# Graph transformer layer: linear attention, edge aggregation and routed expert feed-forward

A Trainium2 kernel in raw Bass, and a series of changes to it. Each change is traced through the code, then its result is given.

Five instruction streams (SP, ACT, Pool, DVE and PE) run one layer over 1250 tokens, held as T = 10 tiles of 128 rows, and are ordered by counted semaphores alone. PE writes projections, attention products and transposes into PSUM banks, while ACT and DVE empty the banks and hand them back through `q_free`, `mm_free` and `tr_free`. The edge aggregation walks groups of G = 4 edge chunks: Pool gathers source rows into `ring`, DVE builds one-hot matrices in `hot`, and PE accumulates their products in one PSUM bank. Tokens are then sorted into expert blocks of 192, at most 14, and a loop over pairs of blocks loads weights into two halves of `ffw`, gathers rows into `xg`, runs both expert matmuls and scatters `yo` to `out`.

## The inputs

The reference program's inputs, by name, type and shape:

~~~text
x: float32 [1250, 512]
src: int32 [20000]
dst: int32 [20000]
edge_weight: float32 [20000]
L0_gnn_W: float32 [512, 512]
L0_gnn_b: float32 [512]
L0_mix_Wq: float32 [512, 512]
L0_mix_bq: float32 [512]
L0_mix_Wk: float32 [512, 512]
L0_mix_bk: float32 [512]
L0_mix_Wv: float32 [512, 512]
L0_mix_bv: float32 [512]
L0_mix_Wo: float32 [512, 512]
L0_mix_bo: float32 [512]
L0_ffn_W1: float32 [8, 512, 1024]
L0_ffn_b1: float32 [8, 1024]
L0_ffn_W2: float32 [8, 1024, 512]
L0_ffn_b2: float32 [8, 512]
L0_ffn_Wg: float32 [512, 8]
L0_ffn_bg: float32 [8]
~~~

## The kernel

This version passes the check below. Parts that the changes do not touch are left out, as marked.

~~~python
from contextlib import ExitStack
import concourse.bass as bass
from concourse import mybir
F32 = mybir.dt.float32
I32 = mybir.dt.int32
U32 = mybir.dt.uint32
ALU = mybir.AluOpType
ACT = mybir.ActivationFunctionType
AX_X = mybir.AxisListType.X
P = 128
N = 1250
D = 512
HEAD = 64
E = 20000
NE = 8
H = 2 * D
T = -(-N // P)
LAST = N - (T - 1) * P
KC = D // P
HC = H // P
NP = T * P
EC = 160
G = 4
DG = 8
BLK = 192
B2ND = BLK - P
BLOCKS = (N + NE * (BLK - 1)) // BLK
PAIRS = BLOCKS // 2
WROW = KC * H + HC * D + HC + KC
EPS = 1e-5
QG = KC * 3
VW = P + 2
assert G == KC and EC * P >= E + 3 * P and EC % (2 * DG) == 0 and BLOCKS % 2 == 0
def n_blocks():
    return [(0, 512), (512, 512), (1024, NP - 1024)]
def transformer_layer(nc, x, src, dst, ew, wq, wk, wv, wo, wg_nn, bq, brow, gate_w, gate_b, experts, out):
    scaled_rows = nc.dram_tensor("scaled_rows", [NP, D], F32)
    token_rows = nc.dram_tensor("token_rows", [NP, 2 * D], F32)
    slot_tokens = nc.dram_tensor("slot_tokens", [BLK * BLOCKS, 1], I32)
    with ExitStack() as ctx:
        def sb(name, shape, dt=F32):
            return ctx.enter_context(nc.sbuf_tensor(name, shape, dt))
        def sem(name):
            return ctx.enter_context(nc.semaphore(name))
# ... lines 45 to 155 left out
        ps = ctx.enter_context(nc.psum_tensor("ps", [P, 8, 512], F32))
        TRB, PRB = (0, 1), (2, 3, 4, 5)
# ... lines 158 to 194 left out
        NB = n_blocks()
# ... lines 196 to 210 left out
        def _(sp):
            for t in range(T - 1):
                sp.dma_start(xres[:, t, :], x[t * P:(t + 1) * P, :]).then_inc(x_in[t], 16)
            sp.wait_ge(x_pad_set, 1)
            sp.dma_start(xres[0:LAST, T - 1, :], x[(T - 1) * P:N, :]).then_inc(x_in[T - 1], 16)
            sp.dma_start(wk_sb, wk).then_inc(wk_in, 16)
            sp.dma_start(wv_sb, wv).then_inc(wv_in, 16)
            sp.wait_ge(mm_free, T)
            sp.dma_start(brow_sb[:, 0, :], brow[3:4, :].to_broadcast([P, D])).then_inc(bo_in, 16)
            sp.wait_ge(late_free, 1)
            sp.dma_start(w_sb, wg_nn).then_inc(wwo_in, 16)
            sp.dma_start(wo_sb, wo).then_inc(wwo_in, 16)
            for t in range(T):
                sp.wait_ge(scaled_ready, t + 1)
                sp.dma_start(scaled_rows[t * P:(t + 1) * P, :], ring[:, t % G, :]).then_inc(scaled_out[t % G], 16)
            for t in range(T):
                sp.wait_ge(rows2_ready, t + 1)
                sp.dma_start(token_rows[t * P:(t + 1) * P, :], rows2[:, t % 2, :]).then_inc(rows2_out[t % 2], 16)
            sp.wait_ge(plan_ready, 1)
            sp.wait_ge(mm_done, len(groups))
            blocks = sp.value_load(plan[0:1, BLOCKS:BLOCKS + 1], min_val=1, max_val=BLOCKS)
            e0 = sp.value_load(plan[0:1, 0:1], min_val=0, max_val=NE - 1)
            sp.dma_start(ffw[:, 0, :], experts[bass.ds(e0, 1), :, :].rearrange("a p n -> p (a n)")).then_inc(w_in[0], 16)
            e1 = sp.value_load(plan[0:1, 1:2], min_val=0, max_val=NE - 1)
            sp.dma_start(ffw[:, 1, :], experts[bass.ds(e1, 1), :, :].rearrange("a p n -> p (a n)")).then_inc(w_in[1], 16)
            with sp.Fori(0, PAIRS - 1) as q:
                for b in range(2):
                    with sp.If(q * 2 + (2 + b) < blocks):
                        sp.wait_ge(y_ready, q * (2 * KC) + (b + 1) * KC)
                        e = sp.value_load(plan[0:1, bass.ds(q * 2 + (2 + b), 1)], min_val=0, max_val=NE - 1)
                        sp.dma_start(ffw[:, b, :], experts[bass.ds(e, 1), :, :].rearrange("a p n -> p (a n)")).then_inc(w_in[b], 16)
        @block.scalar
        def _(act):
            act.dma_start(dst_sb[:, :], dst).then_inc(edges_in, 16)
            act.dma_start(edge[:, 1, :], ew).then_inc(edges_in, 16)
            act.dma_start(src_sb[:, :], src).then_inc(edges_in, 16)
            act.dma_start(wq_sb, wq).then_inc(wq_in, 16)
            act.dma_start(bq_sb[:, :], bq).then_inc(small_in, 16)
            for n in range(3):
                act.dma_start(brow_sb[:, n, :], brow[n:n + 1, :].to_broadcast([P, D])).then_inc(small_in, 16)
            act.dma_start(gw_sb[:, :, :], gate_w).then_inc(small_in, 16)
            act.dma_start(gb_sb[:, :], gate_b.to_broadcast([P, NE])).then_inc(small_in, 16)
            def empty_turn(kind, t, to):
                n = turn_no[(kind, t)]
                act.wait_ge(tr_done, n + 1)
                nc.scalar.activation(to, ps[:, TRB[n % 2], :].rearrange("p (c n) -> p c n", c=KC), ACT.Copy).then_inc(tr_free, 1)
            act.wait_ge(var_ready, 1)
            nc.scalar.activation(std[:, :], veps[:, :], ACT.Sqrt).then_inc(std_ready, 1)
            for t in range(T):
                empty_turn("xn", t, xnT[:, :, t * P:(t + 1) * P])
            act.wait_ge(small_in, 16 * 6)
            def q_bias(n):
                m, cols = n // 3, NB[n % 3][1]
                act.wait_ge(mm_done, n + 1)
                if n >= 2:
                    act.wait_ge(elu_done, n - 1)
                nc.scalar.activation(biased[:, n % 2, 0:cols], ps[:, PRB[n % 4], 0:cols], ACT.Identity,
                                     bias=bq_sb[:, m:m + 1]).then_inc(q_free, 1)
            def exp_low(n):
                cols = NB[n % 3][1] if n < QG else D
                act.wait_ge(low_ready, n + 1)
                if n >= 2:
                    act.wait_ge(elu_done, n - 1)
                nc.scalar.activation(expd[:, n % 2, 0:cols], low[:, n % 2, 0:cols], ACT.Exp).then_inc(exp_done, 1)
            for n in range(QG + T):
                if n < QG:
                    q_bias(n)
                if n:
                    exp_low(n - 1)
            exp_low(QG + T - 1)
            act.wait_ge(root_ask, 1)
            nc.scalar.activation(degroot[:, :], deg[:, :], ACT.Sqrt).then_inc(root_ready, 1)
            empty_turn("kv", 0, kvT[:, :, :])
            empty_turn("agg", 0, xnT[:, :, 0:P])
            for t in range(T):
                if t + 1 < T:
                    empty_turn("agg", t + 1, xnT[:, :, (t + 1) * P:(t + 2) * P])
                if t >= 1:
                    if t >= 3:
                        act.wait_ge(logits_done, t - 2)
                    empty_turn("x2", t - 1, x2T[:, (t - 1) % 2, :, :])
                act.wait_ge(var2_ready, t + 1)
                nc.scalar.activation(std[:, t:t + 1], veps[:, t:t + 1], ACT.Sqrt).then_inc(std2_ready, 1)
            act.wait_ge(logits_done, T - 2)
            empty_turn("x2", T - 1, x2T[:, (T - 1) % 2, :, :])
            act.wait_ge(plan_ready, 1)
            blocks = act.value_load(plan[0:1, BLOCKS:BLOCKS + 1], min_val=1, max_val=BLOCKS)
            with act.Fori(0, PAIRS) as q:
                for b in range(2):
                    with act.If(q * 2 + b < blocks):
                        act.wait_ge(xgT_done, q * 2 + (b + 1))
                        nc.scalar.activation(xgT[:, 0:2, :], ps[:, 0, 0:2 * BLK].rearrange("p (c n) -> p c n", c=2),
                                             ACT.Copy).then_inc(xgT_act, 1)
                        act.wait_ge(w_in[b], q * 16 + 16)
                        for m in range(HC):
                            act.wait_ge(h_done, q * (2 * HC) + (b * HC + m + 1))
                            nc.scalar.activation(hT[:, m, :], ps[:, PRB[m % 4], 0:BLK], ACT.Relu,
                                                 bias=b1[b][:, m:m + 1]).then_inc(h_ready, 1)
        @block.gpsimd
        def _(pool):
            steps = [0]
            def step(ins):
                steps[0] += 1
                ins.then_inc(pool_step, 1)
                pool.wait_ge(pool_step, steps[0])
            step(nc.gpsimd.memset(xres[96:P, T - 1, :], 0.0))
            pool.sem_inc(x_pad_set, 1)
            nc.gpsimd.iota(col_i[:, :], [[1, P]], base=0, channel_multiplier=0)
            nc.gpsimd.iota(chunk_i[:, :], [[1, EC]], base=0, channel_multiplier=0)
            nc.gpsimd.iota(token_i[:, :], [[P, T]], base=0, channel_multiplier=1)
            nc.gpsimd.iota(falling_i[:, :], [[-1, NE]], base=NE, channel_multiplier=0)
            nc.gpsimd.iota(blk_i[:, :], [[1, BLOCKS]], base=0, channel_multiplier=0)
            nc.gpsimd.memset(empty[:, :], N)
            nc.gpsimd.memset(ident[:, :], 0.0)
            nc.gpsimd.memset(before[:, :], 1.0)
            nc.gpsimd.memset(ones[:, :], 1.0)
            nc.gpsimd.memset(zrow[:, :], 0.0)
            nc.gpsimd.memset(same_head[:, :], 0.0)
            step(nc.gpsimd.memset(zero_t[:, :], 0.0))
            step(nc.gpsimd.memset(same_head[0:HEAD, 0:HEAD], 1.0))
            step(nc.gpsimd.memset(same_head[HEAD:P, HEAD:P], 1.0))
            nc.gpsimd.affine_select(out=ident[:, :], in_=ident[:, :], compare_op=ALU.not_equal, fill=1.0,
                                    base=0, pattern=[[-1, P]], channel_multiplier=1)
            step(nc.gpsimd.affine_select(out=before[:, :], in_=before[:, :], compare_op=ALU.is_gt, fill=0.0,
                                         base=0, pattern=[[1, P]], channel_multiplier=-1))
            pool.sem_inc(const_set, 1)
            pool.dma_start(slot_tokens[:, :].rearrange("(p s) a -> p (s a)", p=P), empty[:, :]).then_inc(empty_out, 16)
            pool.wait_ge(walk_ready, 1)
            for s in range(G):
                pool.wait_ge(scaled_out[s], 16 * len(range(s, T, G)))
            with pool.Fori(0, T) as t:
                first = pool.value_load(walk[0:1, bass.ds(t, 1)], min_val=0, max_val=EC)
                g0 = pool.value_load(walk[0:1, bass.ds(t + T, 1)], min_val=0, max_val=T * EC // G)
                g1 = pool.value_load(walk[0:1, bass.ds(t + (T + 1), 1)], min_val=1, max_val=T * EC // G)
                with pool.Fori(g0, g1) as g:
                    c = nc.s_assert_within((g - g0) * G + first, 0, EC - G, skip_runtime_bounds_check_because="DEG makes the ranges end before EC")
                    for j in range(G):
                        pool.wait_ge(summed[j], g)
                        pool.sem_inc(pool_passed, 1)
                        nc.gpsimd.tensor_copy(src_now[:, j:j + 1], src_sb[:, bass.ds(c + j, 1)]).then_inc(it_pool, 1)
                        pool.wait_ge(it_pool, g * G + (j + 1))
                        pool.sem_inc(pool_passed, 1)
                        nc.gpsimd.indirect_dma_start(
                            out=ring[:, j, :], out_offset=None, in_=scaled_rows[:, :],
                            in_offset=bass.IndirectOffsetOnAxis(ap=src_now[:, j:j + 1].bitcast(U32), axis=0),
                        ).then_inc(gathered[j], 16)
            pool.wait_ge(plan_ready, 1)
            pool.wait_ge(empty_out, 16)
            for t in range(T):
                r = P if t < T - 1 else LAST
                nc.gpsimd.indirect_dma_start(
                    out=slot_tokens[:, :], out_offset=bass.IndirectOffsetOnAxis(ap=slot_i[0:r, t:t + 1].bitcast(U32), axis=0),
                    in_=token_i[0:r, t:t + 1], in_offset=None).then_inc(ids_out, 16)
            pool.wait_ge(ids_out, 16 * T)
            pool.dma_start(slots_a[:, 0:BLOCKS], slot_tokens[0:P * BLOCKS, :].rearrange("(s b) a -> s (b a)", s=P)).then_inc(slots_in, 16)
            pool.dma_start(slots_b[:, 0:BLOCKS], slot_tokens[P * BLOCKS:BLK * BLOCKS, :].rearrange("(s b) a -> s (b a)", s=B2ND)).then_inc(slots_in, 16)
            pool.wait_ge(slots_in, 32)
            for b in range(2):
                pool.wait_ge(rows2_out[b], 16 * len(range(b, T, 2)))
            blocks = pool.value_load(plan[0:1, BLOCKS:BLOCKS + 1], min_val=1, max_val=BLOCKS)
            def fetch(i, b, n):
                nc.gpsimd.tensor_copy(now_a[:, b:b + 1], slots_a[:, bass.ds(i, 1)]).then_inc(now_set, 1)
                nc.gpsimd.tensor_copy(now_b[:, b:b + 1], slots_b[:, bass.ds(i, 1)]).then_inc(now_set, 1)
                pool.wait_ge(now_set, n * 2 + 2)
                pool.sem_inc(pool_passed, 1)
                for s, now in enumerate((now_a, now_b)):
                    nc.gpsimd.indirect_dma_start(
                        out=xg[0:now.shape[0], b, s, :], out_offset=None, in_=token_rows[:, :],
                        in_offset=bass.IndirectOffsetOnAxis(ap=now[:, b:b + 1].bitcast(U32), axis=0),
                    ).then_inc(xg_in[b], 16)
            pool.wait_ge(mm_done, len(groups))
            fetch(0, 0, 0)
            with pool.If(blocks > 1):
                fetch(1, 1, 1)
            with pool.Fori(0, PAIRS) as q:
                for b in range(2):
                    with pool.If(q * 2 + b < blocks):
                        pool.wait_ge(yo_ready, q * 4 + (2 * b + 2))
                        pool.sem_inc(pool_passed, 1)
                        for s, now in enumerate((now_a, now_b)):
                            nc.gpsimd.indirect_dma_start(
                                out=out, out_offset=bass.IndirectOffsetOnAxis(ap=now[:, b:b + 1].bitcast(U32), axis=0),
                                in_=yo[0:now.shape[0], b, s, :], in_offset=None,
                                bounds_check=N - 1, oob_is_err=False).then_inc(out_done[b], 16)
                    with pool.If(q * 2 + (b + 2) < blocks):
                        pool.wait_ge(out_done[b], q * 32 + 32)
                        fetch(q * 2 + (b + 2), b, q * 2 + (b + 2))
            pool.wait_ge(out_done[0], ((blocks + 1) // 2) * 32)
            pool.wait_ge(out_done[1], (blocks // 2) * 32)
        @block.vector
        def _(dve):
            steps = [0]
            def step(ins):
                steps[0] += 1
                ins.then_inc(dve_step, 1)
                dve.wait_ge(dve_step, steps[0])
# ... lines 407 to 435 left out
            def out_of(kind, m, b=0):
                n = group_no[(kind, m, b)]
                dve.wait_ge(mm_done, n + 1)
                return n, ps[:, PRB[n % 4], :]
            dve.wait_ge(small_in, 16 * 6)
            def q_low(m, b):
                n = group_no[("q", m, b)]
                cols = NB[b][1]
                dve.wait_ge(q_free, n + 1)
                if n >= 2:
                    dve.wait_ge(exp_done, n - 1)
                v.tensor_scalar(low[:, n % 2, 0:cols], biased[:, n % 2, 0:cols], 0.0, None, ALU.min).then_inc(low_ready, 1)
            def q_sum(m, b):
                n = group_no[("q", m, b)]
                first, cols = NB[b]
                dve.wait_ge(exp_done, n + 1)
                v.scalar_tensor_tensor(out=qT[:, m, first:first + cols], in0=biased[:, n % 2, 0:cols], scalar=0.0,
                                       in1=expd[:, n % 2, 0:cols], op0=ALU.max, op1=ALU.add).then_inc(elu_done, 1)
            qs = [(m, b) for m in range(KC) for b in range(3)]
            for i, (m, b) in enumerate(qs):
# ... lines 456 to 464 left out
            step(ins)
            dve.sem_inc(seen_done, 1)
            step(v.tensor_scalar(seen2[:, 0, :], chunk_f[:, :], 1.0, None, ALU.add))
            step(v.tensor_tensor(seen2[:, 1:T, :], seen[:, 1:T, :], seen2[:, 0:1, :].to_broadcast([1, T - 1, EC]), ALU.mult))
# ... lines 469 to 482 left out
            v.tensor_copy(walk[:, 0:T], first_f[:, :])
            v.memset(walk[:, T:T + 1], 0)
            step(v.tensor_copy(walk[:, T + 1:2 * T + 1], end_f[:, :]))
            dve.sem_inc(walk_ready, 1)
            with dve.Fori(0, EC // (2 * DG)) as i:
                for b in range(2):
                    dve.wait_ge(hot8_used, i * 2)
                    v.tensor_tensor(
                        deg_hot[:, b, :, :], col_f[:, None, :].to_broadcast([P, DG, P]),
                        dst_lof[:, bass.ds(i * (2 * DG) + b * DG, DG)][:, :, None].to_broadcast([P, DG, P]),
                        ALU.is_equal).then_inc(hot8_ready, 1)
            dve.wait_ge(deg_done, 1)
            step(v.tensor_scalar(deg[:, :], ps[:, 7, 0:T], 1.0, None, ALU.add))
            step(v.tensor_scalar(degpos[:, :], deg[:, :], 0.0, None, ALU.is_gt))
            step(v.tensor_scalar(deg[:, :], deg[:, :], 1e-37, None, ALU.max))
            def k_low(t):
                n, bank = out_of("k", t)
                v.tensor_tensor(k_sb[:, t, :], bank, brow_sb[:, 0, :], ALU.add).then_inc(mm_free, 1)
                dve.wait_ge(mm_free, n + 1 - QG)
                if n >= 2:
                    dve.wait_ge(exp_done, n - 1)
                v.tensor_scalar(low[:, n % 2, :], k_sb[:, t, :], 0.0, None, ALU.min).then_inc(low_ready, 1)
            def k_sum(t):
                n = group_no[("k", t, 0)]
                dve.wait_ge(exp_done, n + 1)
                v.scalar_tensor_tensor(out=k_sb[:, t, :], in0=k_sb[:, t, :], scalar=0.0, in1=expd[:, n % 2, :],
                                       op0=ALU.max, op1=ALU.add).then_inc(elu_done, 1)
            for t in range(T):
                k_low(t)
                if t:
                    k_sum(t - 1)
            k_sum(T - 1)
            dve.sem_inc(root_ask, 1)
            step(v.memset(v_sb[:, :, :, P:VW], 1.0))
            for t in range(T):
# ... lines 518 to 545 left out
                for b, (first, cols) in enumerate(NB):
                    n, bank = out_of("norm", j, b)
                    step(v.tensor_scalar(low[:, n % 2, 0:cols], bank[:, 0:cols], 1e-6, None, ALU.add))
                    step(v.reciprocal(low[:, n % 2, 0:cols], low[:, n % 2, 0:cols]))
                    v.tensor_tensor(qT[:, j, first:first + cols], qT[:, j, first:first + cols], low[:, n % 2, 0:cols],
                                    ALU.mult).then_inc(mm_free, 1)
            with dve.Fori(0, T) as t:
                first = dve.value_load(walk[0:1, bass.ds(t, 1)], min_val=0, max_val=EC)
                g0 = dve.value_load(walk[0:1, bass.ds(t + T, 1)], min_val=0, max_val=T * EC // G)
                g1 = dve.value_load(walk[0:1, bass.ds(t + (T + 1), 1)], min_val=1, max_val=T * EC // G)
                with dve.Fori(g0, g1) as g:
                    c = nc.s_assert_within((g - g0) * G + first, 0, EC - G, skip_runtime_bounds_check_because="DEG makes the ranges end before EC")
                    dve.wait_ge(hot_ready[G - 1], g)
                    v.tensor_copy(edge_now[:, :, :], edge[:, :, bass.ds(c, G)]).then_inc(it_dve, 1)
                    dve.wait_ge(it_dve, g * 1 + t + 1)
                    for j in range(G):
                        dve.wait_ge(summed[j], g)
                        v.tensor_scalar(hot[:, j, :], col_t[:, :], edge_now[:, 0, j:j + 1], edge_now[:, 1, j:j + 1],
                                        ALU.is_equal, ALU.mult).then_inc(hot_ready[j], 1)
                dve.wait_ge(tile_summed, t + 1)
                v.scalar_tensor_tensor(out=xn[:, bass.ds(t, 1), :].rearrange("p a n -> p (a n)"), in0=ps[:, 6, :],
                                       scalar=dinv[:, bass.ds(t, 1)], in1=xn[:, bass.ds(t, 1), :].rearrange("p a n -> p (a n)"),
                                       op0=ALU.mult, op1=ALU.add).then_inc(agg_ready, 1)
                v.tensor_scalar(col_t[:, :], col_t[:, :], float(P), None, ALU.add).then_inc(it_dve, 1)
            for t in range(T):
# ... lines 571 to 574 left out
                step(ins)
                dve.sem_inc(mm_free, 1)
                step(v.bn_stats(stat[:, t % 2, :], rows2[:, t % 2, 0:D]))
                step(v.bn_aggr(mv[:, t, :], stat[:, t % 2, :]))
# ... lines 579 to 602 left out
            for i in range(-(-N // BLK)):
                step(v.scalar_tensor_tensor(out=nblk[:, :], in0=count[:, :], scalar=float(i * BLK), in1=nblk[:, :],
                                            op0=ALU.is_gt, op1=ALU.add))
            step(v.tensor_tensor_scan(blk_end[:, :], nblk[:, :], zero_t[:, 0:NE], 0.0, ALU.add, ALU.add))
# ... lines 607 to 611 left out
            step(v.memset(over_t[:, :], 0.0))
            for i in range(1, -(-N // BLK)):
                step(v.scalar_tensor_tensor(out=over_t[:, :], in0=rank_t[:, :], scalar=float(i * BLK), in1=over_t[:, :],
                                            op0=ALU.is_ge, op1=ALU.add))
            step(v.tensor_tensor(start_t[:, :], start_t[:, :], over_t[:, :], ALU.add))
            step(v.scalar_tensor_tensor(out=slot_f[:, :], in0=over_t[:, :], scalar=float(-BLK), in1=rank_t[:, :],
                                        op0=ALU.mult, op1=ALU.add))
            step(v.scalar_tensor_tensor(out=slot_f[:, :], in0=slot_f[:, :], scalar=float(BLOCKS), in1=start_t[:, :],
                                        op0=ALU.mult, op1=ALU.add))
            step(v.tensor_copy(slot_i[:, :], slot_f[:, :]))
            step(v.memset(blk_e[:, :], 0.0))
            for e in range(NE - 1):
                step(v.scalar_tensor_tensor(out=blk_e[:, :], in0=blk_f[:, :], scalar=blk_end[:, e:e + 1], in1=blk_e[:, :],
                                            op0=ALU.is_ge, op1=ALU.add))
            v.tensor_copy(plan[:, 0:BLOCKS], blk_e[0:1, :])
            step(v.tensor_copy(plan[:, BLOCKS:BLOCKS + 1], blk_end[0:1, NE - 1:NE]))
            dve.sem_inc(plan_ready, 1)
            blocks = dve.value_load(plan[0:1, BLOCKS:BLOCKS + 1], min_val=1, max_val=BLOCKS)
            with dve.Fori(0, PAIRS) as q:
                for b in range(2):
                    with dve.If(q * 2 + b < blocks):
                        dve.wait_ge(xgT_done, q * 2 + (b + 1))
                        v.tensor_copy(xgT[:, 2:4, :], ps[:, 1, 0:2 * BLK].rearrange("p (c n) -> p c n", c=2)).then_inc(xgT_dve, 1)
                        dve.wait_ge(w_in[b], q * 16 + 16)
                        for j in range(KC):
                            dve.wait_ge(y_done, q * (2 * KC) + (b * KC + j + 1))
                            v.tensor_scalar(yT[:, j, :], ps[:, 6 + j % 2, 0:BLK], b2[b][:, j:j + 1], None, ALU.add).then_inc(y_ready, 1)
                        dve.wait_ge(yr_done, q * 2 + (b + 1))
                        dve.wait_ge(xg_in[b], q * 32 + 32)
                        dve.wait_ge(out_done[b], q * 32)
                        v.tensor_tensor(yo[:, b, 0, :], ps[:, 0, :], xg[:, b, 0, 0:D], ALU.add).then_inc(yo_ready, 1)
                        v.tensor_tensor(yo[0:B2ND, b, 1, :], ps[0:B2ND, 1, :], xg[0:B2ND, b, 1, 0:D], ALU.add).then_inc(yo_ready, 1)
        @block.tensor
        def _(pe):
            mm = nc.tensor.matmul
            def turn(kind, t, block_of):
                n = turn_no[(kind, t)]
                if n >= 2:
                    pe.wait_ge(tr_free, n - 1)
                for c in range(KC):
                    ins = nc.tensor.transpose(ps[:, TRB[n % 2], c * P:(c + 1) * P], block_of(c), ident[:, :])
                ins.then_inc(tr_done, 1)
            def group(kind, m, b, cols, parts):
                n = group_no[(kind, m, b)]
                if n >= 4 and n - 4 < QG:
                    pe.wait_ge(q_free, n - 3)
                elif n >= 4:
                    pe.wait_ge(mm_free, n - 3 - QG)
                for i, (left, right) in enumerate(parts):
                    ins = mm(ps[:, PRB[n % 4], 0:cols], left, right, start=(i == 0), stop=(i == len(parts) - 1))
                ins.then_inc(mm_done, 1)
# ... lines 663 to 671 left out
            pe.wait_ge(coef_ready, 1)
            pe.wait_ge(q_free, QG)
            per = T * EC // 4
            for n in range(4):
                ins = mm(ps[0:1, 4 + n, 0:per], ones[:, 0:1], late[:, n * per:(n + 1) * per], start=True, stop=True)
            ins.then_inc(seen_done, 1)
            pe.wait_ge(seen_done, 2)
            mm(ps[:, 7, 0:T], zrow[:, 0:P], zrow[:, 0:T], start=True, stop=False)
            with pe.Fori(0, EC // (2 * DG)) as i:
                for b in range(2):
                    pe.wait_ge(hot8_ready, i * 2 + (b + 1))
                    for c in range(DG):
                        ins = mm(ps[:, 7, 0:T], deg_hot[:, b, c, :],
                                 deg_coef[:, bass.ds(i * (2 * DG) + (b * DG + c), 1), :].rearrange("p a t -> p (a t)"),
                                 start=False, stop=False)
                    ins.then_inc(hot8_used, 1)
            mm(ps[:, 7, 0:T], zrow[:, 0:P], zrow[:, 0:T], start=False, stop=True).then_inc(deg_done, 1)
            pe.wait_ge(deg_done, 1)
            pe.sem_inc(late_free, 1)
            pe.wait_ge(wk_in, 16)
            for t in range(T):
                group("k", t, 0, D, [(xnT[:, c, t * P:(t + 1) * P], wk_sb[:, c, :]) for c in range(KC)])
            pe.wait_ge(wv_in, 16)
            for t in range(T):
                group("v", t, 0, D, [(xnT[:, c, t * P:(t + 1) * P], wv_sb[:, c, :]) for c in range(KC)])
            pe.wait_ge(elu_done, QG + T)
            pe.wait_ge(mm_free, 2 * T)
            pe.wait_ge(root_ready, 1)
# ... lines 700 to 703 left out
                             v_sb[0:r, t, j, :], start=(t == 0), stop=(t == T - 1))
            ins.then_inc(kv_done, 1)
            pe.wait_ge(kv_masked, 1)
            turn("kv", 0, lambda c: kvm[:, c, :])
            pe.wait_ge(wwo_in, 32)
            pe.wait_ge(tr_free, turn_no[("kv", 0)] + 1)
            pe.wait_ge(elu_done, QG + T)
            for j in range(KC):
                group("m", j, 0, D, [(kvT[:, j, :], wo_sb[:, j, :])])
            for j in range(KC):
                for b, (first, cols) in enumerate(NB):
                    group("norm", j, b, cols, [(ksm[:, j, :], qT[:, j, first:first + cols])])
            with pe.Fori(0, T) as t:
                g0 = pe.value_load(walk[0:1, bass.ds(t + T, 1)], min_val=0, max_val=T * EC // G)
                g1 = pe.value_load(walk[0:1, bass.ds(t + (T + 1), 1)], min_val=1, max_val=T * EC // G)
                pe.wait_ge(agg_ready, t)
                mm(ps[:, 6, :], zrow[:, 0:P], zrow[:, :], start=True, stop=False)
                with pe.Fori(g0, g1) as g:
                    for j in range(G):
                        pe.wait_ge(gathered[j], g * 16 + 16)
                        pe.wait_ge(hot_ready[j], g + 1)
                        mm(ps[:, 6, :], hot[:, j, :], ring[:, j, :], start=False, stop=False).then_inc(summed[j], 1)
                mm(ps[:, 6, :], zrow[:, 0:P], zrow[:, :], start=False, stop=True).then_inc(tile_summed, 1)
            def agg_turn(t):
                pe.wait_ge(agg_ready, t + 1)
                turn("agg", t, lambda c: xn[:, t, c * P:(c + 1) * P])
            def x2_turn(t):
                pe.wait_ge(rows2_ready, t + 1)
                turn("x2", t, lambda c: rows2[:, t % 2, D + c * P:D + (c + 1) * P])
            def gate(t):
                pe.wait_ge(tr_free, turn_no[("x2", t)] + 1)
                for c in range(KC):
                    ins = mm(ps[:, 6, t * NE:(t + 1) * NE], x2T[:, t % 2, c, :], gw_sb[:, c, :], start=(c == 0), stop=(c == KC - 1))
                ins.then_inc(logits_done, 1)
# ... lines 738 to 748 left out
            gate(T - 1)
            pe.wait_ge(choice_ready, 1)
            every = choice[:, :, :].rearrange("p t e -> p (t e)")
            mm(ps[:, 7, 0:T * NE], before[:, :], every, start=True, stop=True)
            mm(ps[:, 7, 256:256 + T * NE], ones[:, :], every, start=True, stop=True).then_inc(rank_done, 1)
            pe.wait_ge(plan_ready, 1)
            blocks = pe.value_load(plan[0:1, BLOCKS:BLOCKS + 1], min_val=1, max_val=BLOCKS)
            with pe.Fori(0, PAIRS) as q:
                for b in range(2):
                    with pe.If(q * 2 + b < blocks):
                        pe.wait_ge(xg_in[b], q * 32 + 32)
                        pe.wait_ge(yo_ready, q * 4 + 2 * b)
                        for c in range(KC):
                            at = (c % 2) * BLK
                            nc.tensor.transpose(ps[:, c // 2, at:at + P], xg[:, b, 0, D + c * P:D + (c + 1) * P], ident[:, :])
                            ins = nc.tensor.transpose(ps[:, c // 2, at + P:at + BLK],
                                                      xg[0:B2ND, b, 1, D + c * P:D + (c + 1) * P], ident[0:B2ND, 0:B2ND])
                        ins.then_inc(xgT_done, 1)
# ... lines 767 to 769 left out
                        for m in range(HC):
                            if m >= 4:
                                pe.wait_ge(h_ready, q * (2 * HC) + (b * HC + m - 3))
                            for c in range(KC):
                                ins = mm(ps[:, PRB[m % 4], 0:BLK], w1[b][:, c, m * P:(m + 1) * P], xgT[:, c, :],
                                         start=(c == 0), stop=(c == KC - 1))
                            ins.then_inc(h_done, 1)
                        for j in range(KC):
                            if j >= 2:
                                pe.wait_ge(y_ready, q * (2 * KC) + (b * KC + j - 1))
                            for m in range(HC):
                                if j == 0:
                                    pe.wait_ge(h_ready, q * (2 * HC) + (b * HC + m + 1))
                                ins = mm(ps[:, 6 + j % 2, 0:BLK], w2[b][:, m, j * P:(j + 1) * P], hT[:, m, :],
                                         start=(m == 0), stop=(m == HC - 1))
                            ins.then_inc(y_done, 1)
                        for j in range(KC):
                            pe.wait_ge(y_ready, q * (2 * KC) + (b * KC + j + 1))
                            nc.tensor.transpose(ps[:, 0, j * P:(j + 1) * P], yT[:, j, 0:P], ident[:, :])
                            ins = nc.tensor.transpose(ps[0:B2ND, 1, j * P:(j + 1) * P], yT[:, j, P:BLK], ident[:, :])
                        ins.then_inc(yr_done, 1)
def kernel(**inputs):
    import numpy as np
    import concourse.bacc as bacc
    from concourse.bass_utils import run_bass_kernel_spmd
    a = {k: np.asarray(v) for k, v in inputs.items()}
    def chunks(e):
        return np.ascontiguousarray(e.reshape(EC, P).T)
    def rows(w):
        return np.ascontiguousarray(w.reshape(-1, P, w.shape[-1]).transpose(1, 0, 2))
    pad = EC * P - E
    experts = np.concatenate([
        a["L0_ffn_W1"].reshape(NE, KC, P, H).transpose(0, 2, 1, 3).reshape(NE, P, KC * H),
        a["L0_ffn_W2"].reshape(NE, HC, P, D).transpose(0, 2, 1, 3).reshape(NE, P, HC * D),
        a["L0_ffn_b1"].reshape(NE, HC, P).transpose(0, 2, 1),
        a["L0_ffn_b2"].reshape(NE, KC, P).transpose(0, 2, 1)], axis=2)
    arrays = {
        "x": a["x"],
        "src": chunks(np.concatenate([a["src"], np.zeros(pad, a["src"].dtype)])),
        "dst": chunks(np.concatenate([a["dst"], np.full(pad, -1, a["dst"].dtype)])),
        "ew": chunks(np.concatenate([a["edge_weight"], np.zeros(pad, a["edge_weight"].dtype)])),
        "wq": rows(a["L0_mix_Wq"].T), "wk": rows(a["L0_mix_Wk"].T), "wv": rows(a["L0_mix_Wv"].T), "wo": rows(a["L0_mix_Wo"].T),
        "wg_nn": rows(a["L0_gnn_W"]),
        "bq": np.ascontiguousarray(a["L0_mix_bq"].reshape(KC, P).T),
        "brow": np.stack([a["L0_mix_bk"], a["L0_mix_bv"], a["L0_gnn_b"], a["L0_mix_bo"]]),
        "gate_w": rows(a["L0_ffn_Wg"]),
        "gate_b": a["L0_ffn_bg"].reshape(1, NE),
        "experts": np.ascontiguousarray(experts),
    }
    nc = bacc.Bacc("TRN2", target_bir_lowering=False, num_devices=1)
    args = {k: nc.dram_tensor(f"in_{k}", v.shape, mybir.dt.from_np(v.dtype), kind="ExternalInput").ap() for k, v in arrays.items()}
    out = nc.dram_tensor("out_x", (N, D), F32, kind="ExternalOutput").ap()
    transformer_layer(nc, **args, out=out)
    r = run_bass_kernel_spmd(nc, [{f"in_{k}": v for k, v in arrays.items()}], core_ids=[0])
    return r.results[0]["out_x"]
~~~

## The check

Each version is built for the chip and then run in the instruction-level simulator with its race detector on. The run must end, and the outputs must be finite and agree with the reference within bounds. A version can fail by a data race (a PSUM bank conflict among them), a semaphore race, a deadlock, NaN or inf, wrong values, a read of memory that it has not written, or a refusal by the build. The simulator fills memory that was never written with NaN and refuses most reads of bytes that still belong to an earlier tile.

## Change 1, to the kernel above

This one passes the check and is taken as given; a later change starts from it.

~~~diff
--- before.py
+++ after.py
@@ -372,7 +372,6 @@
                 nc.gpsimd.tensor_copy(now_a[:, b:b + 1], slots_a[:, bass.ds(i, 1)]).then_inc(now_set, 1)
                 nc.gpsimd.tensor_copy(now_b[:, b:b + 1], slots_b[:, bass.ds(i, 1)]).then_inc(now_set, 1)
                 pool.wait_ge(now_set, n * 2 + 2)
-                pool.sem_inc(pool_passed, 1)
                 for s, now in enumerate((now_a, now_b)):
                     nc.gpsimd.indirect_dma_start(
                         out=xg[0:now.shape[0], b, s, :], out_offset=None, in_=token_rows[:, :],
@@ -386,7 +385,6 @@
                 for b in range(2):
                     with pool.If(q * 2 + b < blocks):
                         pool.wait_ge(yo_ready, q * 4 + (2 * b + 2))
-                        pool.sem_inc(pool_passed, 1)
                         for s, now in enumerate((now_a, now_b)):
                             nc.gpsimd.indirect_dma_start(
                                 out=out, out_offset=bass.IndirectOffsetOnAxis(ap=now[:, b:b + 1].bitcast(U32), axis=0),
~~~

## Change 2, on top of change 1

~~~diff
--- before.py
+++ after.py
@@ -236,7 +236,7 @@
             with sp.Fori(0, PAIRS - 1) as q:
                 for b in range(2):
                     with sp.If(q * 2 + (2 + b) < blocks):
-                        sp.wait_ge(y_ready, q * (2 * KC) + (b + 1) * KC)
+                        sp.wait_ge(y_done, q * (2 * KC) + (b + 1) * KC)
                         e = sp.value_load(plan[0:1, bass.ds(q * 2 + (2 + b), 1)], min_val=0, max_val=NE - 1)
                         sp.dma_start(ffw[:, b, :], experts[bass.ds(e, 1), :, :].rearrange("a p n -> p (a n)")).then_inc(w_in[b], 16)
         @block.scalar
@@ -344,11 +344,11 @@
                 g1 = pool.value_load(walk[0:1, bass.ds(t + (T + 1), 1)], min_val=1, max_val=T * EC // G)
                 with pool.Fori(g0, g1) as g:
                     c = nc.s_assert_within((g - g0) * G + first, 0, EC - G, skip_runtime_bounds_check_because="DEG makes the ranges end before EC")
+                    nc.gpsimd.tensor_copy(src_now[:, :], src_sb[:, bass.ds(c, G)]).then_inc(it_pool, 1)
+                    pool.wait_ge(it_pool, g + 1)
+                    pool.sem_inc(pool_passed, 1)
                     for j in range(G):
                         pool.wait_ge(summed[j], g)
-                        pool.sem_inc(pool_passed, 1)
-                        nc.gpsimd.tensor_copy(src_now[:, j:j + 1], src_sb[:, bass.ds(c + j, 1)]).then_inc(it_pool, 1)
-                        pool.wait_ge(it_pool, g * G + (j + 1))
                         pool.sem_inc(pool_passed, 1)
                         nc.gpsimd.indirect_dma_start(
                             out=ring[:, j, :], out_offset=None, in_=scaled_rows[:, :],
@@ -372,6 +372,7 @@
                 nc.gpsimd.tensor_copy(now_a[:, b:b + 1], slots_a[:, bass.ds(i, 1)]).then_inc(now_set, 1)
                 nc.gpsimd.tensor_copy(now_b[:, b:b + 1], slots_b[:, bass.ds(i, 1)]).then_inc(now_set, 1)
                 pool.wait_ge(now_set, n * 2 + 2)
+                pool.sem_inc(pool_passed, 1)
                 for s, now in enumerate((now_a, now_b)):
                     nc.gpsimd.indirect_dma_start(
                         out=xg[0:now.shape[0], b, s, :], out_offset=None, in_=token_rows[:, :],
@@ -385,6 +386,7 @@
                 for b in range(2):
                     with pool.If(q * 2 + b < blocks):
                         pool.wait_ge(yo_ready, q * 4 + (2 * b + 2))
+                        pool.sem_inc(pool_passed, 1)
                         for s, now in enumerate((now_a, now_b)):
                             nc.gpsimd.indirect_dma_start(
                                 out=out, out_offset=bass.IndirectOffsetOnAxis(ap=now[:, b:b + 1].bitcast(U32), axis=0),
@@ -553,7 +555,6 @@
                 g1 = dve.value_load(walk[0:1, bass.ds(t + (T + 1), 1)], min_val=1, max_val=T * EC // G)
                 with dve.Fori(g0, g1) as g:
                     c = nc.s_assert_within((g - g0) * G + first, 0, EC - G, skip_runtime_bounds_check_because="DEG makes the ranges end before EC")
-                    dve.wait_ge(hot_ready[G - 1], g)
                     v.tensor_copy(edge_now[:, :, :], edge[:, :, bass.ds(c, G)]).then_inc(it_dve, 1)
                     dve.wait_ge(it_dve, g * 1 + t + 1)
                     for j in range(G):
~~~

The change makes SP's weight reload wait on `y_done`, copies `src_now` once per group ahead of the `summed` waits, drops DVE's `hot_ready` wait, and restores two `pool_passed` increments. Two things are to be checked: whether all reads of `ffw[:, b, :]`, `b2[b]` included, are over when the reload starts, and whether the previous group's reads of `src_now` and `edge_now` are over before each is rewritten.

SP's reload writes all of `ffw[:, b, :]`, the `b2[b]` columns included. It waits for `y_done` at 8q + 4b + 4, the same count that releases DVE's last `tensor_scalar` reading `b2[b][:, j:j + 1]`, so that read is not ordered before the write. This fault lies behind `sp.wait_ge(plan_ready, 1)`, after the whole aggregation.

In the version it starts from, column j of `src_now` was copied after `pool.wait_ge(summed[j], g)`, and the matmul behind that count had waited on `gathered[j]`. Now `nc.gpsimd.tensor_copy(src_now[:, :], src_sb[:, bass.ds(c, G)])` comes first. In group 0 the `summed` waits ask for 0, so Pool issues four gathers and goes on to group 1's copy with no `gathered[0]` increment awaited. The Trainium skill's "GPSIMD Engine Reference" says that consecutive Pool instructions are no barrier between the cores, so the copy races with a gather still reading its indices.

`edge_now` also loses its wait on the fourth `hot` instruction's read. DVE reaches that loop only after draining twelve `"norm"` groups; no wait in Pool's loop before group 1's copy asks for any of them.

Verdict: it fails with a data race.

Result: the version failed with a data race.

~~~text
RaceCondition: Single-core race (core 0)
WRITE(src_now) without proper synchronization with prior op READ(src_now) that updates gathered0 to 16, but this WRITE only waited on gathered0 >= 0.
Prior Instruction I-636 :  PL DMACopy out=[dt.float32@ring_set:[[2048, 128], [1, 512]]] in=[dt.float32@scaled_rows_set:[[512, 1280], [1, 512]], dt.uint32@src_now_set:[[4, 128], [1, 1]], R[Pool_last_index_634]] queue=qPoolDynamic mode=Copy oob_is_err=True cce_op=AluOpType.bypass single_packet=False ant_dge_precooked=False  update:S[gathered0]+=16
Current Instruction I-617 :  PL TensorCopy out=[dt.int32@src_now_set:[[4, 128], [1, 4]]] in=[dt.int32@src_sb_set:R[Pool_tmp_626][[160, 128], [1, 4]]]  update:S[it_pool]++1
~~~

## Change 3, to the kernel above

~~~diff
--- before.py
+++ after.py
@@ -707,7 +707,6 @@
             turn("kv", 0, lambda c: kvm[:, c, :])
             pe.wait_ge(wwo_in, 32)
             pe.wait_ge(tr_free, turn_no[("kv", 0)] + 1)
-            pe.wait_ge(elu_done, QG + T)
             for j in range(KC):
                 group("m", j, 0, D, [(kvT[:, j, :], wo_sb[:, j, :])])
             for j in range(KC):
@@ -788,6 +787,7 @@
                             nc.tensor.transpose(ps[:, 0, j * P:(j + 1) * P], yT[:, j, 0:P], ident[:, :])
                             ins = nc.tensor.transpose(ps[0:B2ND, 1, j * P:(j + 1) * P], yT[:, j, P:BLK], ident[:, :])
                         ins.then_inc(yr_done, 1)
+qs_all = [(m, b) for m in range(KC) for b in range(3)]
 def kernel(**inputs):
     import numpy as np
     import concourse.bacc as bacc
~~~

The change removes the `elu_done` wait that PE makes just before the `"m"` groups and adds an unused module-level list, `qs_all`. Two things are to be checked: whether PE has already waited for every `elu_done` increment that the reads of `qT` in the `"norm"` groups need, and whether the remaining waits cover `kvT` and `wo_sb` for the `"m"` groups.

`q_sum` writes a slice of `qT` for each of the 12 pairs in `qs`, and `k_sum` runs 10 times; every one ends in `.then_inc(elu_done, 1)`. The total is 22, which is `QG + T`. After the `"v"` groups PE already passes `pe.wait_ge(elu_done, QG + T)`, and no printed line lowers that semaphore. PE takes its waits in program order, so the count stood at 22 before the deleted line was reached. The `"norm"` matmuls therefore read `qT` after all 12 writes. DVE's later multiply into a slice follows `out_of("norm", j, b)`, which waits for the matmul that read the slice.

ACT writes `kvT` in `empty_turn("kv", 0, kvT[:, :, :])` and then increments `tr_free`; PE keeps `pe.wait_ge(tr_free, turn_no[("kv", 0)] + 1)`. SP's loads of `w_sb` and `wo_sb` add 16 each to `wwo_in`, and `pe.wait_ge(wwo_in, 32)` needs both in full. Both operands of the `"m"` groups are covered.

The list `qs_all` only holds pairs of integers and is read by no printed line.

Verdict: it passes the check.

Result: the version passed the check.

## Change 4, to the kernel above

~~~diff
--- before.py
+++ after.py
@@ -26,6 +26,7 @@
 B2ND = BLK - P
 BLOCKS = (N + NE * (BLK - 1)) // BLK
 PAIRS = BLOCKS // 2
+MIN_BLOCKS = -(-N // BLK)
 WROW = KC * H + HC * D + HC + KC
 EPS = 1e-5
 QG = KC * 3
@@ -228,7 +229,7 @@
                 sp.dma_start(token_rows[t * P:(t + 1) * P, :], rows2[:, t % 2, :]).then_inc(rows2_out[t % 2], 16)
             sp.wait_ge(plan_ready, 1)
             sp.wait_ge(mm_done, len(groups))
-            blocks = sp.value_load(plan[0:1, BLOCKS:BLOCKS + 1], min_val=1, max_val=BLOCKS)
+            blocks = sp.value_load(plan[0:1, BLOCKS:BLOCKS + 1], min_val=MIN_BLOCKS, max_val=BLOCKS)
             e0 = sp.value_load(plan[0:1, 0:1], min_val=0, max_val=NE - 1)
             sp.dma_start(ffw[:, 0, :], experts[bass.ds(e0, 1), :, :].rearrange("a p n -> p (a n)")).then_inc(w_in[0], 16)
             e1 = sp.value_load(plan[0:1, 1:2], min_val=0, max_val=NE - 1)
~~~

The change defines `MIN_BLOCKS` as N over `BLK` rounded up and uses it as the lower bound of SP's load of `blocks`. Two things are to be checked: whether the block count that DVE writes into `plan` always lies between `MIN_BLOCKS` and `BLOCKS`, and whether SP's conditional reloads of `ffw` still cover the same blocks that the other engines process.

DVE's loop over `range(-(-N // BLK))` has 7 trips and adds 1 to `nblk` for each i with `count` above 192i, so each expert gets its count over 192, rounded up. `tensor_tensor_scan` sums these into `blk_end`, and its last entry goes to `plan[:, BLOCKS:BLOCKS + 1]`. The 1250 tokens have one slot each. A sum of rounded-up quotients is at least 1250 over 192 rounded up, which is 7 and equals `MIN_BLOCKS`. Each quotient rounds up by at most 191/192, so the sum is at most 2778 over 192 rounded down, which is 14 and equals `BLOCKS`. The new bound admits every value that can be stored.

SP still loads the same element of `plan` as the other engines; only the declared minimum differs. It loads `ffw` for blocks 0 and 1 without a condition, and both exist because the count is at least 7. Its loop tests `q * 2 + (2 + b) < blocks` for q from 0 to 5, which is blocks 2 to 13. The others test `q * 2 + b < blocks` for q from 0 to 6. Each processed block thus has exactly one weight load.

Verdict: it passes the check.

Result: the version passed the check.

## Change 5, on top of change 4

~~~diff
--- before.py
+++ after.py
@@ -295,7 +295,7 @@
             act.wait_ge(logits_done, T - 2)
             empty_turn("x2", T - 1, x2T[:, (T - 1) % 2, :, :])
             act.wait_ge(plan_ready, 1)
-            blocks = act.value_load(plan[0:1, BLOCKS:BLOCKS + 1], min_val=1, max_val=BLOCKS)
+            blocks = act.value_load(plan[0:1, BLOCKS:BLOCKS + 1], min_val=MIN_BLOCKS, max_val=BLOCKS)
             with act.Fori(0, PAIRS) as q:
                 for b in range(2):
                     with act.If(q * 2 + b < blocks):
@@ -346,7 +346,7 @@
                 with pool.Fori(g0, g1) as g:
                     c = nc.s_assert_within((g - g0) * G + first, 0, EC - G, skip_runtime_bounds_check_because="DEG makes the ranges end before EC")
                     for j in range(G):
-                        pool.wait_ge(summed[j], g)
+                        pool.wait_ge(summed[j], g + 1)
                         pool.sem_inc(pool_passed, 1)
                         nc.gpsimd.tensor_copy(src_now[:, j:j + 1], src_sb[:, bass.ds(c + j, 1)]).then_inc(it_pool, 1)
                         pool.wait_ge(it_pool, g * G + (j + 1))
@@ -368,7 +368,7 @@
             pool.wait_ge(slots_in, 32)
             for b in range(2):
                 pool.wait_ge(rows2_out[b], 16 * len(range(b, T, 2)))
-            blocks = pool.value_load(plan[0:1, BLOCKS:BLOCKS + 1], min_val=1, max_val=BLOCKS)
+            blocks = pool.value_load(plan[0:1, BLOCKS:BLOCKS + 1], min_val=MIN_BLOCKS, max_val=BLOCKS)
             def fetch(i, b, n):
                 nc.gpsimd.tensor_copy(now_a[:, b:b + 1], slots_a[:, bass.ds(i, 1)]).then_inc(now_set, 1)
                 nc.gpsimd.tensor_copy(now_b[:, b:b + 1], slots_b[:, bass.ds(i, 1)]).then_inc(now_set, 1)
@@ -381,12 +381,11 @@
                     ).then_inc(xg_in[b], 16)
             pool.wait_ge(mm_done, len(groups))
             fetch(0, 0, 0)
-            with pool.If(blocks > 1):
-                fetch(1, 1, 1)
+            fetch(1, 1, 1)
             with pool.Fori(0, PAIRS) as q:
                 for b in range(2):
                     with pool.If(q * 2 + b < blocks):
-                        pool.wait_ge(yo_ready, q * 4 + (2 * b + 2))
+                        pool.wait_ge(yo_ready, q * 4 + (2 * b + 3))
                         pool.sem_inc(pool_passed, 1)
                         for s, now in enumerate((now_a, now_b)):
                             nc.gpsimd.indirect_dma_start(
@@ -487,7 +486,7 @@
             dve.sem_inc(walk_ready, 1)
             with dve.Fori(0, EC // (2 * DG)) as i:
                 for b in range(2):
-                    dve.wait_ge(hot8_used, i * 2)
+                    dve.wait_ge(hot8_used, i * 2 + 1)
                     v.tensor_tensor(
                         deg_hot[:, b, :, :], col_f[:, None, :].to_broadcast([P, DG, P]),
                         dst_lof[:, bass.ds(i * (2 * DG) + b * DG, DG)][:, :, None].to_broadcast([P, DG, P]),
@@ -550,13 +549,16 @@
                     step(v.reciprocal(low[:, n % 2, 0:cols], low[:, n % 2, 0:cols]))
                     v.tensor_tensor(qT[:, j, first:first + cols], qT[:, j, first:first + cols], low[:, n % 2, 0:cols],
                                     ALU.mult).then_inc(mm_free, 1)
+            for j in range(G):
+                dve.sem_inc(hot_ready[j], 1)
+            dve.sem_inc(agg_ready, 1)
             with dve.Fori(0, T) as t:
                 first = dve.value_load(walk[0:1, bass.ds(t, 1)], min_val=0, max_val=EC)
                 g0 = dve.value_load(walk[0:1, bass.ds(t + T, 1)], min_val=0, max_val=T * EC // G)
                 g1 = dve.value_load(walk[0:1, bass.ds(t + (T + 1), 1)], min_val=1, max_val=T * EC // G)
                 with dve.Fori(g0, g1) as g:
                     c = nc.s_assert_within((g - g0) * G + first, 0, EC - G, skip_runtime_bounds_check_because="DEG makes the ranges end before EC")
-                    dve.wait_ge(hot_ready[G - 1], g)
+                    dve.wait_ge(hot_ready[G - 1], g + 1)
                     v.tensor_copy(edge_now[:, :, :], edge[:, :, bass.ds(c, G)]).then_inc(it_dve, 1)
                     dve.wait_ge(it_dve, g * 1 + t + 1)
                     for j in range(G):
@@ -678,6 +680,7 @@
             ins.then_inc(seen_done, 1)
             pe.wait_ge(seen_done, 2)
             mm(ps[:, 7, 0:T], zrow[:, 0:P], zrow[:, 0:T], start=True, stop=False)
+            pe.sem_inc(hot8_used, 1)
             with pe.Fori(0, EC // (2 * DG)) as i:
                 for b in range(2):
                     pe.wait_ge(hot8_ready, i * 2 + (b + 1))
@@ -714,19 +717,21 @@
             for j in range(KC):
                 for b, (first, cols) in enumerate(NB):
                     group("norm", j, b, cols, [(ksm[:, j, :], qT[:, j, first:first + cols])])
+            for j in range(G):
+                pe.sem_inc(summed[j], 1)
             with pe.Fori(0, T) as t:
                 g0 = pe.value_load(walk[0:1, bass.ds(t + T, 1)], min_val=0, max_val=T * EC // G)
                 g1 = pe.value_load(walk[0:1, bass.ds(t + (T + 1), 1)], min_val=1, max_val=T * EC // G)
-                pe.wait_ge(agg_ready, t)
+                pe.wait_ge(agg_ready, t + 1)
                 mm(ps[:, 6, :], zrow[:, 0:P], zrow[:, :], start=True, stop=False)
                 with pe.Fori(g0, g1) as g:
                     for j in range(G):
                         pe.wait_ge(gathered[j], g * 16 + 16)
-                        pe.wait_ge(hot_ready[j], g + 1)
+                        pe.wait_ge(hot_ready[j], g + 2)
                         mm(ps[:, 6, :], hot[:, j, :], ring[:, j, :], start=False, stop=False).then_inc(summed[j], 1)
                 mm(ps[:, 6, :], zrow[:, 0:P], zrow[:, :], start=False, stop=True).then_inc(tile_summed, 1)
             def agg_turn(t):
-                pe.wait_ge(agg_ready, t + 1)
+                pe.wait_ge(agg_ready, t + 2)
                 turn("agg", t, lambda c: xn[:, t, c * P:(c + 1) * P])
             def x2_turn(t):
                 pe.wait_ge(rows2_ready, t + 1)
@@ -753,12 +758,12 @@
             mm(ps[:, 7, 0:T * NE], before[:, :], every, start=True, stop=True)
             mm(ps[:, 7, 256:256 + T * NE], ones[:, :], every, start=True, stop=True).then_inc(rank_done, 1)
             pe.wait_ge(plan_ready, 1)
-            blocks = pe.value_load(plan[0:1, BLOCKS:BLOCKS + 1], min_val=1, max_val=BLOCKS)
+            blocks = pe.value_load(plan[0:1, BLOCKS:BLOCKS + 1], min_val=MIN_BLOCKS, max_val=BLOCKS)
             with pe.Fori(0, PAIRS) as q:
                 for b in range(2):
                     with pe.If(q * 2 + b < blocks):
                         pe.wait_ge(xg_in[b], q * 32 + 32)
-                        pe.wait_ge(yo_ready, q * 4 + 2 * b)
+                        pe.wait_ge(yo_ready, q * 4 + 2 * b + 1)
                         for c in range(KC):
                             at = (c % 2) * BLK
                             nc.tensor.transpose(ps[:, c // 2, at:at + P], xg[:, b, 0, D + c * P:D + (c + 1) * P], ident[:, :])
~~~

The change extends `MIN_BLOCKS` to other engines, makes `fetch(1, 1, 1)` unconditional, adds initial increments of `hot8_used`, `summed`, `hot_ready` and `agg_ready`, and raises several wait thresholds by one, two `yo_ready` waits included. Two things are to be checked: whether each raised threshold on the four pre-incremented semaphores keeps its old meaning, and whether the `yo_ready` counts awaited by Pool and PE can be reached.

The thresholds on `hot8_used`, `agg_ready` and `hot_ready` rise by one at each printed wait, matching their one early increment. For `summed[j]`, Pool's wait becomes `pool.wait_ge(summed[j], g + 1)`, which still means that group g - 1's matmul is done. DVE waits on `summed[j]` too, before it writes `hot[:, j, :]`, and that line is still `dve.wait_ge(summed[j], g)`.

PE adds 1 to each `summed[j]` before its loop. In group 1, DVE asks for 1, and that early increment alone satisfies it. DVE has written `hot[:, 0, :]` for group 0, and PE's matmul for group 0 reads it after waiting on `gathered[0]` and `hot_ready[0]`. Unless group 1 opens a new tile, where DVE first waits on `tile_summed`, nothing holds DVE's group 1 write back until that matmul finishes, so the write races with the read.

`yo_ready` receives no early increment, yet PE waits for 1 before block 0. DVE's first increment needs `xgT_done` and `yr_done`, which PE issues only after that wait, so the circle is closed. The block loop follows the aggregation on both engines, so the race on `hot` comes first.

Verdict: it fails with a data race.

Result: the version failed with a data race.

~~~text
RaceCondition: Single-core race (core 0)
WRITE(hot) without proper synchronization with prior op READ(hot) which is PE instruction #396, but this WRITE is only synchronized with PE instructions through #394.
Prior Instruction I-2368 :  PE Matmult wait:S[hot_ready0]>=R[PE_tmp_2365] out=[dt.float32@ps_set+3072:[[4096, 128], [1, 512]]] in=[dt.float32@ring_set:[[2048, 128], [1, 512]], dt.float32@hot_set:[[512, 128], [1, 128]]] start_tensor_calc=False stop_tensor_calc=False tile_size=(128, 128) tile_position=(0, 0)  update:S[summed0]++1
[cut]
~~~

## Change 6, to the kernel above

~~~diff
--- before.py
+++ after.py
@@ -236,7 +236,7 @@
             with sp.Fori(0, PAIRS - 1) as q:
                 for b in range(2):
                     with sp.If(q * 2 + (2 + b) < blocks):
-                        sp.wait_ge(y_ready, q * (2 * KC) + (b + 1) * KC)
+                        sp.wait_ge(y_done, q * (2 * KC) + (b + 1) * KC)
                         e = sp.value_load(plan[0:1, bass.ds(q * 2 + (2 + b), 1)], min_val=0, max_val=NE - 1)
                         sp.dma_start(ffw[:, b, :], experts[bass.ds(e, 1), :, :].rearrange("a p n -> p (a n)")).then_inc(w_in[b], 16)
         @block.scalar
~~~

The change makes SP wait on `y_done`, which PE increments, instead of `y_ready`, which DVE increments, before it reloads `ffw[:, b, :]` for a later block. Two things are to be checked: whether PE's reads of `w1[b]` and `w2[b]` are all complete at the awaited count, and whether DVE's reads of `b2[b]` for that block are complete before the reload writes it.

SP waits for `y_done` at 8q + 4b + 4, which PE reaches with the last matmul of its fourth output group. The matmuls on `w1[b]` and the other groups on `w2[b]` come earlier in PE's program, and the Trainium skill's "TensorE: Matmul & The Clock Gate" says that matmuls complete in program order. PE's reads of the half are therefore over. ACT's reads of `b1[b]` are over too, since PE waited for all eight `h_ready` increments of the block.

DVE waits for `y_done` at 8q + 4b + j + 1, then reads `b2[b][:, j:j + 1]` and adds 1 to `y_ready`. Before group j = 3, PE waits for `y_ready` at 8q + 4b + 2, which shows only that the adds for j = 0 and j = 1 are done. The fourth `y_done` increment says nothing about the adds for j = 2 and j = 3.

In the first trip with b = 0, SP is released at count 4 while DVE's add for j = 2 may still be reading its column of `b2[0]`. The reload rewrites the whole of `ffw[:, 0, :]`, biases included, so the two accesses race.

Verdict: it fails with a data race.

Result: the version failed with a data race.

~~~text
RaceCondition: Single-core race (core 0)
WRITE(ffw) without proper synchronization with prior op READ(ffw) which is DVE instruction #625, but this WRITE is only synchronized with DVE instructions through #624. The current op is SDMA packets on HWDGE queue of SP (qSPDynamicHW) engines 0,1,2,3,4,5,6,7,8,9,10,11,12,13,14,15 (#37 on engine 0).
Prior Instruction I-1737 : DVE TensorScalarPtr wait:S[y_done]>=R[DVE_tmp_1734] out=[dt.float32@qT__set+2688:[[5120, 128], [1, 192]]] in=[dt.float32@ps_set+3072:[[4096, 128], [1, 192]], dt.float32@ffw_set+8202:[[16408, 128], [1, 1]]] op0=AluOpType.add reverse0=False op1=AluOpType.bypass reverse1=False apply_transpose=False is_tensor_scalar_addr=False is_scalar_tensor_tensor=False is_tensor_tensor_scan=False negate_second_output=False  update:S[y_ready]++1
[cut]
~~~
